# A change to a kernel

A Trainium2 kernel in raw Bass. Each change is traced through the code before it is run; then its result is given, and at the end why.

## The inputs

From the reference program:

~~~python
kernel_name = 'mk_vit_tower_d4_tok_img768_r4_ed808c'
~~~

The reference program's inputs, by name, type and shape:

~~~text
x: float32 [32, 3, 96, 96]
L0_tok_g1: float32 [36, 768]
L0_tok_W: float32 [192, 768]
L0_tok_b: float32 [192]
L0_tok_g2: float32 [36, 192]
L0_attn_w_qkv: float32 [192, 2304]
L0_attn_scale: float32 [12]
L0_attn_w_out: float32 [768, 192]
L0_attn_b_out: float32 [192]
L0_ffn_w_fc_sh: float32 [192, 192]
L0_ffn_w_proj_sh: float32 [192, 192]
L0_ffn_w1: float32 [8, 192, 192]
L0_ffn_w2: float32 [8, 192, 192]
L0_ffn_router_w: float32 [8, 192]
L0_ffn_balance_bias: float32 [8]
L1_attn_w_qkv: float32 [192, 576]
L1_attn_w_proj: float32 [192, 192]
L1_attn_b_proj: float32 [192]
L1_ffn_in_weight: float32 [768, 192]
L1_ffn_in_bias: float32 [768]
L1_ffn_out_weight: float32 [768, 192]
L2_attn_W_attn: float32 [192, 576]
L2_attn_b_attn: float32 [576]
L2_attn_W_proj: float32 [192, 192]
L2_attn_b_proj: float32 [192]
L2_ffn_gumbel_weights: float32 [3]
L2_ffn_n1l_g: float32 [192]
L2_ffn_n1l_b: float32 [192]
L2_ffn_n1s_g: float32 [192]
L2_ffn_n1s_b: float32 [192]
L2_ffn_w_qkv: float32 [192, 576]
L2_ffn_w_proj: float32 [192, 192]
L2_ffn_b_proj: float32 [192]
L2_ffn_n2l_g: float32 [192]
L2_ffn_n2l_b: float32 [192]
L2_ffn_n2s_g: float32 [192]
L2_ffn_n2s_b: float32 [192]
L2_ffn_w_fc1: float32 [192, 768]
L2_ffn_b_fc1: float32 [768]
L2_ffn_w_fc2: float32 [768, 192]
L2_ffn_b_fc2: float32 [192]
L3_attn_in_proj_w: float32 [16, 768, 192]
L3_attn_conv_w: float32 [16, 384, 1, 4]
L3_attn_conv_b: float32 [16, 384]
L3_attn_x_proj_w: float32 [16, 80, 384]
L3_attn_dt_proj_w: float32 [16, 384, 48]
L3_attn_dt_proj_b: float32 [16, 384]
L3_attn_A_log: float32 [16, 384, 16]
L3_attn_D: float32 [16, 384]
L3_attn_out_proj_w: float32 [16, 192, 384]
L3_attn_norm_w: float32 [16, 192]
L3_attn_final_norm_w: float32 [192]
L3_ffn_enc_w: float32 [192, 64]
L3_ffn_enc_b: float32 [64]
L3_ffn_sw_w: float32 [64, 8]
L3_ffn_sw_b: float32 [8]
L3_ffn_w1: float32 [8, 192, 64]
L3_ffn_b1: float32 [8, 64]
L3_ffn_w2: float32 [8, 64, 192]
L3_ffn_b2: float32 [8, 192]
~~~

## The kernel

This version passes the check below. Parts that the changes do not touch are left out, as marked.

~~~python
from contextlib import ExitStack
import numpy as np
import concourse.bass as bass
from concourse import mybir
F32 = mybir.dt.float32
BF16 = mybir.dt.bfloat16
ALU = mybir.AluOpType
ACT = mybir.ActivationFunctionType
AX = mybir.AxisListType
B = 32
N = 36
C = 192
T = B * N
CP = 96
KC = C // CP
IMG = 3
TW = IMG * N
NT = -(-B // IMG)
TP = NT * TW
CH = 384
NCH = T // CH
HALF = T // 2
Q4 = T // 4
# ... lines 24 to 29 left out
DI = 384
JC = DI // 128
ST = 16
DR = 48
# ... lines 34 to 36 left out
        self.sem = nc.alloc_semaphore(name)
        self.base = 0
        self.total = 0
    def at(self, n):
        return n + self.base
# ... lines 42 to 51 left out
def after_first(n):
    return not isinstance(n, int) or n > 0
def bc(ap, shape):
    return ap.broadcast_to(shape)
def build(nc, a, out):
    ctx = ExitStack()
    sig = {}
    def S(name):
        if name not in sig:
            sig[name] = Signal(nc, name)
        return sig[name]
    def sb(stack, name, shape, dt=F32):
        return stack.enter_context(nc.sbuf_tensor(name, shape, dt))
    with ctx:
        h = sb(ctx, "h", [CP, KC, TP])
        xn = sb(ctx, "xn", [CP, KC, TP])
        ones_mean = sb(ctx, "ones_mean", [128, 128])
        ident = sb(ctx, "ident", [128, 128])
        ident_bf = sb(ctx, "ident_bf", [TW, TW], BF16)
        eps = sb(ctx, "eps", [128, 2])
        ones_row = sb(ctx, "ones_row", [1, 128])
        ps = ctx.enter_context(nc.psum_tensor("ps", [128, 8, 512], F32))
        def loaded(group):
            return S("loaded_" + group)
        NB = T // 128
# ... lines 77 to 454 left out
        def project(group, src, weight, bias, dst, res, width=CH):
# ... lines 456 to 504 left out
        def patch_embedding():
            with ExitStack() as st:
# ... lines 507 to 520 left out
                squared, gained, summed, ms_made, root, inv = (S("tok_squared"), S("tok_gained"), S("tok_summed"),
                                                              S("tok_ms"), S("tok_root"), S("tok_inv"))
                embedded, y_done, y_squared, y_gained = S("tok_embedded"), S("tok_y"), S("tok_y_squared"), S("tok_y_gained")
                with nc.Block() as block:
# ... lines 525 to 532 left out
                    def _(act):
# ... lines 534 to 537 left out
                        act.activation(s1[:, :], ps[:CP, 6, :B], ACT.Sqrt, bias=eps[:CP, 1:2],
                                       scale=C / (N * 768.0)).then_inc(root.sem, 1)
# ... lines 540 to 542 left out
                        act.activation(s2[:, :], ps[:CP, 7, :B], ACT.Sqrt, bias=eps[:CP, 1:2],
                                       scale=1.0 / N).then_inc(root.sem, 1)
# ... lines 545 to 632 left out
        def route(name, group, top_n, logits, balance, comb_t):
            tiles = T // 128
            pad = 8 - top_n
            with ExitStack() as st:
# ... lines 637 to 643 left out
                made, scored, stepped, combined, turned = (S("route_logits"), S("route_scored"), S("route_stepped"),
# ... lines 645 to 715 left out
        def l0_ffn():
            with ExitStack() as st:
# ... lines 718 to 725 left out
                hid = sb(st, "moe_hid", [CP, 2, KC, CH])
# ... lines 727 to 739 left out
                hidden, relued, shared_out, weighted, summed, added = (
                    S("moe_hidden"), S("moe_relued"), S("moe_rc_made"), S("moe_weighted"), S("moe_summed"), S("moe_added"))
                with nc.Block() as block:
                    @block.tensor
                    def _(pe):
                        pe.wait_ge(loaded("moe").sem, loaded("moe").total)
                        def first(c, e):
# ... lines 747 to 817 left out
        def gelu_mlp(group, x, chunks, width, variants, bias1, bias2, res, dst, hs):
            hidden, gelued, summed, added, partly = (S("mlp_hidden"), S("mlp_gelued"), S("mlp_summed"), S("mlp_added"),
# ... lines 820 to 824 left out
            with nc.Block() as block:
                @block.tensor
                def _(pe):
                    pe.wait_ge(loaded(group).sem, loaded(group).total)
                    def chunk(c):
                        cols = bass.ds(c * width + col0, width)
# ... lines 831 to 867 left out
                def _(dve):
                    def chunk(c):
                        dve.wait_ge(summed.sem, summed.at(c + 1))
                        cols = bass.ds(c * width + col0, width)
# ... lines 872 to 991 left out
        def l3_ffn():
            R = 64
            with ExitStack() as st:
# ... lines 995 to 1006 left out
                hid = sb(st, "f3_hid", [128, 4, CH])
# ... lines 1008 to 1014 left out
                with nc.Block() as block:
# ... lines 1016 to 1024 left out
                    def _(act):
                        act.wait_ge(encoded.sem, encoded.at(1))
                        act.activation(enc[:, :].rearrange("p (c t) -> p c t", c=NCH), ps[:R, 0:NCH, :CH], ACT.Identity,
                                       bias=be[:, 0:1])
# ... lines 1029 to 1035 left out
                hidden, gelued, weighted, summed, added = (S("f3_hidden"), S("f3_gelued"), S("f3_weighted"),
                                                           S("f3_summed"), S("f3_added"))
                picks = pick[:, :, :].rearrange("p (c e) r -> p c (e r)", e=2)
                with nc.Block() as block:
                    @block.tensor
                    def _(pe):
                        def chunk(c):
                            cols = bass.ds(c * CH, CH)
# ... lines 1044 to 1065 left out
                    def _(act):
                        def chunk(c):
                            for m in range(4):
# ... lines 1069 to 1072 left out
                                act.activation(g[:, m, :], ps[:, m % 2, :CH], ACT.Gelu,
                                               bias=b1[:, m:m + 1]).then_inc(gelued.sem, 1)
# ... lines 1075 to 1078 left out
                    def _(dve):
                        def chunk(c):
                            if after_first(c):
                                dve.wait_ge(summed.sem, summed.at(c))
                            for m in range(4):
                                dve.wait_ge(gelued.sem, gelued.at(4 * c + m + 1))
                                dve.tensor_tensor(hid[:, m, :], g[:, m, :], ps[:, 2 + m % 2, :CH],
# ... lines 1086 to 1088 left out
                            dve.tensor_tensor(hc, hc, ps[:CP, 4:6, :CH], ALU.add).then_inc(added.sem, 1)
                        chunk(0)
                        with dve.Fori(1, NCH) as c:
                            chunk(c)
        def l3_mamba():
            SP = 2 * ST
# ... lines 1095 to 1110 stand in the diff
                w_next = sb(st, "m_w_next", [128, JC, ST + 1 + C])
# ... lines 1112 to 1119 stand in the diff
                w1p = sb(st, "m_w1p", [128, JC, Q4])
                yz = w1p
                u = sb(st, "m_u_t", [128, 2, JC, Q4])
                ndt = sb(st, "m_ndt", [128, 2, JC, Q4])
                dtu = sb(st, "m_dtu", [128, 2, JC, Q4])
                zs = sb(st, "m_zs", [128, 2, JC, Q4])
                proj = sb(st, "m_proj", [PR, 2, Q4])
# ... lines 1127 to 1133 stand in the diff
                u_made, conv0, conv, u_ready = S("m_u_made"), S("m_conv0"), S("m_conv"), S("m_u_ready")
# ... lines 1135 to 1141 stand in the diff
                def cols(q):
                    return slice(q * Q4, (q + 1) * Q4)
                def images(ap):
                    return ap.rearrange("p (b t) -> p b t", t=N)
                def wide(bank):
                    return ps[:, bank:bank + 2, :].rearrange("p b c -> p (b c)")[:, :JQ]
                def pieces(bank):
                    flat = wide(bank)
                    for j, lo, hi, first in ((0, 0, Q4, True), (1, Q4, 512, False), (1, 512, 2 * Q4, True),
                                             (2, 2 * Q4, JQ, False)):
                        yield j, flat[:, lo:hi], slice(lo - j * Q4, hi - j * Q4), first
                def started(Q):
                    return not (isinstance(Q, int) and Q < 0)
                class Norm:
                    @staticmethod
# ... lines 1157 to 1209 stand in the diff
                        if after_first(4 * R):
                            dve.wait_ge(sp_dve.sem, sp_dve.at(4 * R))
                        dve.wait_ge(u_made.sem, u_made.at(R + 1))
                        for j in range(JC):
                            last = dve.tensor_scalar(cv[:, j, :], wide(WB)[:, j * Q4:(j + 1) * Q4], w_mid[:, j, TAP + 3:TAP + 4],
                                                     w_mid[:, j, TAP + 4:TAP + 5], ALU.mult, ALU.add)
                        last.then_inc(conv0.sem, 1)
                    @staticmethod
                    def tap(dve, R, s):
                        if s == 1:
                            dve.wait_ge(conv0.sem, conv0.at(R + 1))
                        else:
                            dve.wait_ge(conv.sem, conv.at(3 * R + s - 1))
                        for j in range(JC):
                            o = images(cv[:, j, :])[:, :, s:]
                            last = dve.scalar_tensor_tensor(o, images(wide(WB)[:, j * Q4:(j + 1) * Q4])[:, :, :N - s],
# ... lines 1226 to 1246 stand in the diff
                        last.then_inc(proj_made.sem, 1)
                    @staticmethod
                    def copy_proj(act, P, q):
                        act.wait_ge(proj_made.sem, proj_made.at(P + 1))
# ... lines 1251 to 1256 stand in the diff
                        pe.wait_ge(proj_copied.sem, proj_copied.at(P + 1))
                        for j, o, t, first in pieces(WB):
                            last = pe.matmul(o, w_dt[:, j * 128:(j + 1) * 128], proj[:DR, q % 2, t], start=first, stop=True,
# ... lines 1260 to 1275 stand in the diff
                        act.activation(w1p[:, :, :], eu[:, :, :], ACT.Identity, bias=1.0).then_inc(sp_act.sem, 1)
                    @staticmethod
                    def softplus_log(act, P):
                        act.wait_ge(sp_dve.sem, sp_dve.at(4 * P + 1))
                        act.activation(w1p[:, :, :], w1p[:, :, :], ACT.Ln).then_inc(sp_act.sem, 1)
                    @staticmethod
                    def rest(dve, P):
                        dve.wait_ge(sp_act.sem, sp_act.at(5 * P + 4))
                        dve.scalar_tensor_tensor(eu[:, :, :], w1p[:, :, :], 1.0, eu[:, :, :], ALU.subtract,
                                                 ALU.subtract).then_inc(sp_dve.sem, 1)
                    @staticmethod
                    def relu_and_log(dve, P):
                        dve.wait_ge(sp_act.sem, sp_act.at(5 * P + 5))
                        dve.scalar_tensor_tensor(cv[:, :, :], cv[:, :, :], 0.0, w1p[:, :, :], ALU.max,
                                                 ALU.add).then_inc(sp_dve.sem, 1)
                    @staticmethod
                    def minus_dt(dve, P, q):
                        dve.wait_ge(sp_dve.sem, sp_dve.at(4 * P + 2))
                        if after_first(P - 1):
                            dve.wait_ge(decayed.sem, decayed.at(ST * (P - 1)))
# ... lines 1296 to 1304 left out
                    def spread_rows(sp, P, q):
# ... lines 1306 to 1311 left out
                        if P >= 2:
                            sp.wait_ge(driven_pool.sem, driven_pool.at(NDP * (P - 1)))
                            sp.wait_ge(driven_dve.sem, driven_dve.at(NDD * (P - 1)))
                        sp.dma_start(bcs[:, q % 2, 0:ST, :], bc(bc_rows[q % 2, 0:ST, :].unsqueeze(0), [128, ST, Q4])
                                     ).then_inc(b_spread.sem, 16)
                        if P >= 2:
                            sp.wait_ge(read_out.sem, read_out.at(ST * (P - 1)))
                        sp.dma_start(bcs[:, q % 2, ST:SP, :], bc(bc_rows[q % 2, ST:SP, :].unsqueeze(0), [128, ST, Q4])
                                     ).then_inc(c_spread.sem, 16)
                def set_a(act, l, Q):
                    act.wait_ge(w_scan.sem, w_scan.at(16 * (l + 1)))
                    if after_first(Q):
                        act.wait_ge(decayed.sem, decayed.at(ST * Q))
                    act.activation(a_pos[:, :, :], w_next[:, :, :ST], ACT.Exp).then_inc(a_set.sem, 1)
                def set_d(act, l, Q):
                    if after_first(Q):
                        act.wait_ge(y_summed.sem, y_summed.at(ST * (Q - 1) + 1))
# ... lines 1329 to 1331 left out
                def set_w(act, l, Q):
                    if after_first(Q):
                        act.wait_ge(out_made.sem, out_made.at(Q))
                    act.activation(w_now[:, :, :], w_next[:, :, ST + 1:], ACT.Copy).then_inc(w_set.sem, 1)
                def decays(act, Q, q, n, l):
                    if n == 0:
                        act.wait_ge(sp_dve.sem, sp_dve.at(4 * Q + 3))
                        act.wait_ge(a_set.sem, a_set.at(l + 1))
                    if after_first(ST * Q + n - 1):
                        act.wait_ge(scanned.sem, scanned.at(ST * Q + n - 1))
                    for j in range(JC):
                        d = images(wide(DECAY + 2 * (n % 2))[:, j * Q4:(j + 1) * Q4])
# ... lines 1344 to 1356 stand in the diff
                    pool.wait_ge(b_spread.sem, b_spread.at(16 * (Q + 1)))
                    if after_first(ST * (Q - 1) + n + 1):
                        pool.wait_ge(y_summed.sem, y_summed.at(ST * (Q - 1) + n + 1))
                    pool.tensor_tensor(hid[:, n, :, :], dtu[:, q % 2, :, :], bc(bcs[:, q % 2, n:n + 1, :], [128, JC, Q4]),
                                       ALU.mult).then_inc(driven_pool.sem, 1)
                def scan(dve, Q, q, n):
                    dve.wait_ge(decayed.sem, decayed.at(ST * Q + n + 1))
                    if n in DRIVE_DVE:
                        dve.wait_ge(driven_dve.sem, driven_dve.at(NDD * Q + DRIVE_DVE.index(n) + 1))
                    else:
                        dve.wait_ge(driven_pool.sem, driven_pool.at(NDP * Q + DRIVE_POOL.index(n) + 1))
                    v = hid[:, n, :, :].rearrange("p j t -> p (j t)")
                    dve.tensor_tensor_scan(v, wide(DECAY + 2 * (n % 2)), v, 0.0, ALU.mult, ALU.add).then_inc(scanned.sem, 1)
                def read(pool, Q, q, n):
                    pool.wait_ge(scanned.sem, scanned.at(ST * Q + n + 1))
                    if n == 0:
                        pool.wait_ge(c_spread.sem, c_spread.at(16 * (Q + 1)))
                    pool.tensor_tensor(hid[:, n, :, :], hid[:, n, :, :], bc(bcs[:, q % 2, ST + n:ST + n + 1, :], [128, JC, Q4]),
                                       ALU.mult).then_inc(read_out.sem, 1)
                def skip_y(pe, Q, q, l):
                    pe.wait_ge(u_ready.sem, u_ready.at(Q + 1))
                    pe.wait_ge(d_set.sem, d_set.at(l + 1))
                    if after_first(Q):
                        pe.wait_ge(gated.sem, gated.at(Q))
                    for j, o, t, first in pieces(YB):
                        pe.matmul(o, diag_d[:, j, :], u[:, q % 2, j, t], start=first, stop=False, skip_group_check=True)
                def sum_y(pe, Q, q, n):
                    pe.wait_ge(read_out.sem, read_out.at(ST * Q + n + 1))
                    v = hid[:, n, :, :].rearrange("p j t -> p (j t)")
                    for lo, hi in ((0, 512), (512, JQ)):
                        last = pe.matmul(wide(YB)[:, lo:hi], ident[:, :], v[:, lo:hi], start=False, stop=n == ST - 1,
                                         skip_group_check=True)
                    last.then_inc(y_summed.sem, 1)
                def gate(dve, Q, q):
                    dve.wait_ge(y_summed.sem, y_summed.at(ST * (Q + 1)))
                    dve.wait_ge(z_ready.sem, z_ready.at(Q + 1))
                    if after_first(Q):
                        dve.wait_ge(out_made.sem, out_made.at(Q))
                    dve.tensor_tensor(yz[:, :, :], zs[:, q % 2, :, :], wide(YB).rearrange("p (j t) -> p j t", j=JC),
                                      ALU.mult).then_inc(gated.sem, 1)
                def out_proj(pe, Q, l, more):
                    pe.wait_ge(gated.sem, gated.at(Q + 1))
                    pe.wait_ge(w_set.sem, w_set.at(l + 1))
                    if more:
                        pe.wait_ge(sp_act.sem, sp_act.at(5 * (Q + 2) + 1))
                    for m in range(KC):
                        for j in range(JC):
                            last = pe.matmul(ps[:CP, WB + m, :Q4], w_now[:, j, m * CP:(m + 1) * CP], yz[:, j, :],
                                             start=j == 0, stop=j == JC - 1)
                    last.then_inc(out_made.sem, 1)
                def add_out(dve, Q, q):
                    dve.wait_ge(out_made.sem, out_made.at(Q + 1))
                    dve.tensor_tensor(x[:, :, cols(q)], x[:, :, cols(q)], ps[:CP, WB:WB + 2, :Q4], ALU.add).then_inc(added.sem, 1)
                with nc.Block() as block:
                    @block.sync
# ... lines 1412 to 1419 stand in the diff
                            sp.dma_start(w_mid[:, :, :], a["m_w_mid"][l]).then_inc(w_mid_got.sem, 16)
                            sp.dma_start(w_dt[:, :], a["m_w_dt"][l]).then_inc(w_mid_got.sem, 16)
                        def scan_weights(l):
                            if l:
                                sp.wait_ge(a_set.sem, a_set.at(l))
                                sp.wait_ge(d_set.sem, d_set.at(l))
                                sp.wait_ge(w_set.sem, w_set.at(l))
                            sp.dma_start(w_next[:, :, :], a["m_w_scan"][l]).then_inc(w_scan.sem, 16)
                        def layer(l, last):
                            Q = 4 * l
                            Prepare.spread_rows(sp, Q + 1, 1)
                            if not last:
                                scan_weights(l + 1)
                            Prepare.spread_rows(sp, Q + 2, 2)
                            if not last:
                                in_weights(l + 1)
# ... lines 1436 to 1445 stand in the diff
                            layer(l, l == LAYERS - 1)
                    @block.gpsimd
                    def _(pool):
                        def layer(l, last):
                            for q in range(4):
# ... lines 1451 to 1465 stand in the diff
                        layer(0, False)
                        with pool.Fori(1, LAYERS - 1) as l:
                            layer(l, False)
                        layer(LAYERS - 1, True)
                        for n in range(ST - LAG, ST):
                            read(pool, QUARTERS - 1, 3, n)
                    @block.tensor
                    def _(pe):
                        def layer(l, last):
                            for q in range(4):
                                Q, P, p = 4 * l + q, 4 * l + q + 1, (q + 1) % 4
                                before = started(Q - 1)
                                more = not (last and q == 3)
# ... lines 1479 to 1519 stand in the diff
                        layer(LAYERS - 1, True)
                        for n in range(13, ST):
                            sum_y(pe, QUARTERS - 1, 3, n)
                        out_proj(pe, QUARTERS - 1, LAYERS - 1, False)
                    @block.scalar
                    def _(act):
                        def layer(l, last):
                            for q in range(4):
                                Q, P, p = 4 * l + q, 4 * l + q + 1, (q + 1) % 4
                                more = not (last and q == 3)
                                norm = not (last and q >= 2)
                                if q == 0:
                                    set_a(act, l, Q)
                                decays(act, Q, q, 0, l)
# ... lines 1534 to 1574 stand in the diff
                        layer(LAYERS - 1, True)
                    @block.vector
                    def _(dve):
                        def layer(l, last):
                            for q in range(4):
                                Q, P, p = 4 * l + q, 4 * l + q + 1, (q + 1) % 4
                                before = started(Q - 1)
# ... lines 1582 to 1608 stand in the diff
                            Norm.scale(dve, R, R, 0)
                            Prepare.tap0(dve, R, 0)
                            for s in range(1, 4):
                                Prepare.tap(dve, R, s)
                            if R == 0:
                                Prepare.rest(dve, 0)
# ... lines 1615 to 1620 stand in the diff
                        layer(LAYERS - 1, True)
                        gate(dve, QUARTERS - 1, 3)
                        add_out(dve, QUARTERS - 1, 3)
            with ExitStack() as st:
                fw = sb(st, "final_w", [CP, KC])
                sq = sb(st, "fin_sq", [CP, KC, T])
                std = sb(st, "fin_std", [CP, T])
                fsq, fms, fstd, finv = S("fin_squared"), S("fin_ms"), S("fin_std_made"), S("fin_steps")
                with nc.Block() as block:
                    @block.sync
                    def _(sp):
                        sp.dma_start(fw[:, :], a["final_w"]).then_inc(loaded("final").counted(16), 16)
                    @block.scalar
                    def _(act):
                        act.activation(sq[:, :, :], xn[:, :, :T], ACT.Square).then_inc(fsq.sem, 1)
                        act.wait_ge(fms.sem, fms.at(1))
                        act.activation(std[:, :].rearrange("p (c t) -> p c t", c=NCH), ps[:CP, 0:NCH, :CH], ACT.Sqrt,
                                       bias=eps[:CP, 0:1]).then_inc(fstd.sem, 1)
# ... lines 1639 to 1688 left out
def layouts(i):
# ... lines 1690 to 1752 left out
    proj = i["L3_attn_x_proj_w"].transpose(0, 2, 1)
# ... lines 1754 to 1779 left out
~~~

## The check

Each version is built for the chip and then run in the instruction-level simulator with its race detector on. The run must end, and the outputs must be finite and agree with the reference within bounds. A version can fail by a data race, a semaphore race, a deadlock, NaN or inf, wrong values, a read of memory that it has not written, or a refusal by the build. The simulator fills memory that was never written with NaN and refuses most reads of bytes that still belong to an earlier tile. The race detector takes semaphore waits and drains, with what follows from them, as order. Queue order serves between TensorE's matmuls and transposes, except in the row-tile case below; on another engine it does not order a compute instruction's write after an earlier compute instruction's read, whatever the distance. It also counts as data races, when nothing orders them, two engines on one PSUM bank and 32-partition quadrant, reads included; two matmuls from different row tiles of one tiling mode into one bank and quadrant; and two Pool instructions in which different Q7 cores both read or both write the same 16 partitions, the cores being counted from each operand's start partition. A wait on an engine's compute instruction covers its earlier compute instructions. Most reads of SBUF or PSUM bytes last written under another tensor's name are refused, padding included.

## Change 1, to the kernel above

~~~diff
--- before.py
+++ after.py
@@ -1095,16 +1095,19 @@
             PR = DR + SP
             TAP = PR
             JQ = JC * Q4
-            DRIVE_DVE = (1, 2, 3, 10, 11)
+            DRIVE_DVE = (0, 1, 4, 9, 10, 11, 15)
+            ROW_BANK = {0: 1, 1: 0, 9: 1, 10: 1, 11: 1, 15: 0}
+            ROWS = tuple(ROW_BANK)
             DRIVE_POOL = tuple(n for n in range(ST) if n not in DRIVE_DVE)
             NDD, NDP = len(DRIVE_DVE), len(DRIVE_POOL)
-            LEAD, LAG = 3, 2
+            LEAD, LAG = 4, 1
             DECAY, YB, WB = 0, 4, 6
             QUARTERS = 4 * LAYERS
             x = xn
             layer_norm(h, xn, "ln8")
             with ExitStack() as st:
-                w_in = sb(st, "m_w_in", [CP, KC, 2 * DI])
+                w_in = sb(st, "m_w_in", [CP, KC, DI])
+                w_gate = sb(st, "m_w_gate", [CP, KC, DI])
                 w_norm = sb(st, "m_w_norm", [CP, LAYERS, KC])
                 w_mid = sb(st, "m_w_mid", [128, JC, PR + 6])
                 w_dt = sb(st, "m_w_dt", [DR, DI])
@@ -1112,8 +1115,7 @@
                 w_now = sb(st, "m_w_now", [128, JC, C])
                 diag_d = sb(st, "m_diag_d", [128, JC, 128])
                 a_pos = sb(st, "m_a_pos", [128, JC, ST])
-                rs = sb(st, "m_rs", [CP, Q4])
-                hn = sb(st, "m_hn", [CP, KC, Q4])
+                hn = sb(st, "m_hn", [CP, 2, KC, Q4])
                 sq = hn
                 cv = sb(st, "m_cv", [128, JC, Q4])
                 eu = sb(st, "m_eu", [128, JC, Q4])
@@ -1127,7 +1129,8 @@
                 bcs = sb(st, "m_bcs", [128, 2, 2 * ST, Q4])
                 hid = sb(st, "m_hid", [128, ST, JC, Q4])
                 bc_rows = nc.dram_tensor("bc_rows", [2, SP, Q4], F32, kind="Internal").ap()
-                w_in_got, w_mid_got, w_norm_got = S("m_w_in_got"), S("m_w_mid_got"), S("m_w_norm_got")
+                w_in_got, w_gate_got, w_mid_got, w_norm_got = (S("m_w_in_got"), S("m_w_gate_got"), S("m_w_mid_got"),
+                                                              S("m_w_norm_got"))
                 w_scan, w_set, a_set, d_set = S("m_w_scan"), S("m_w_set"), S("m_a_set"), S("m_d_set")
                 cleared = S("m_cleared")
                 squared, ms, rstd, normed = S("m_squared"), S("m_ms"), S("m_rstd"), S("m_normed")
@@ -1135,7 +1138,7 @@
                 z_made, z_ready = S("m_z_made"), S("m_z_ready")
                 proj_made, proj_copied, dt_made, sp_act, sp_dve = (S("m_proj_made"), S("m_proj_copied"), S("m_dt_made"),
                                                                    S("m_softplus_act"), S("m_softplus_dve"))
-                bc_out, b_spread, c_spread = S("m_bc_out"), S("m_b_spread"), S("m_c_spread")
+                bc_out, b_spread, c_spread, b_row = S("m_bc_out"), S("m_b_spread"), S("m_c_spread"), S("m_b_row")
                 decayed, driven_dve, driven_pool, scanned, read_out, y_summed = (
                     S("m_decayed"), S("m_driven_dve"), S("m_driven_pool"), S("m_scanned"), S("m_read_out"), S("m_y_summed"))
                 gated, out_made, added = S("m_gated"), S("m_out_made"), S("m_added")
@@ -1157,53 +1160,55 @@
                     def square(act, R, q):
                         if after_first(R - 3):
                             act.wait_ge(added.sem, added.at(R - 3))
-                        if after_first(R):
-                            act.wait_ge(z_made.sem, z_made.at(R))
-                        act.activation(sq[:, :, :], x[:, :, cols(q)], ACT.Square).then_inc(squared.sem, 1)
-                    @staticmethod
-                    def mean(pe, R):
+                        if after_first(R - 1):
+                            act.wait_ge(z_made.sem, z_made.at(R - 1))
+                        act.activation(sq[:, q % 2, :, :], x[:, :, cols(q)], ACT.Square).then_inc(squared.sem, 1)
+                    @staticmethod
+                    def mean(pe, R, q):
                         pe.wait_ge(squared.sem, squared.at(R + 1))
                         if after_first(R):
                             pe.wait_ge(sp_act.sem, sp_act.at(5 * (R - 1) + 1))
                         if after_first(R - 2):
                             pe.wait_ge(added.sem, added.at(R - 2))
                         for k in range(KC):
-                            last = pe.matmul(ps[:CP, WB, :Q4], ones_mean[:CP, :CP], sq[:, k, :], start=k == 0, stop=k == KC - 1)
+                            last = pe.matmul(ps[:CP, WB, :Q4], ones_mean[:CP, :CP], sq[:, q % 2, k, :], start=k == 0, stop=k == KC - 1)
                         last.then_inc(ms.sem, 1)
                     @staticmethod
-                    def log(act, R):
+                    def log(act, R, q):
                         act.wait_ge(ms.sem, ms.at(R + 1))
-                        act.activation(rs[:, :], ps[:CP, WB, :Q4], ACT.Ln, bias=eps[:CP, 0:1]).then_inc(rstd.sem, 1)
-                    @staticmethod
-                    def exp(act, R):
+                        act.activation(hn[:, q % 2, 0, :], ps[:CP, WB, :Q4], ACT.Ln, bias=eps[:CP, 0:1]).then_inc(rstd.sem, 1)
+                    @staticmethod
+                    def exp(act, R, q):
                         act.wait_ge(rstd.sem, rstd.at(2 * R + 1))
-                        act.activation(ps[:CP, WB, :Q4], rs[:, :], ACT.Exp, scale=-0.5).then_inc(rstd.sem, 1)
+                        act.activation(ps[:CP, WB, :Q4], hn[:, q % 2, 0, :], ACT.Exp, scale=-0.5).then_inc(rstd.sem, 1)
                     @staticmethod
                     def scale(dve, R, q, l):
                         dve.wait_ge(rstd.sem, rstd.at(2 * R + 2))
                         for k in range(KC):
                             w = w_norm[:, l, k:k + 1] if isinstance(l, int) else w_norm[:, bass.ds(l, 1), k]
-                            last = dve.scalar_tensor_tensor(hn[:, k, :], x[:, k, cols(q)], w, ps[:CP, WB, :Q4],
+                            last = dve.scalar_tensor_tensor(hn[:, q % 2, k, :], x[:, k, cols(q)], w, ps[:CP, WB, :Q4],
                                                             ALU.mult, ALU.mult)
                         last.then_inc(normed.sem, 1)
                 class Prepare:
                     @staticmethod
-                    def in_proj(pe, first_column, made):
+                    def in_proj(pe, w, q, made):
                         for j, o, t, first in pieces(WB):
                             for k in range(KC):
-                                c = first_column + j * 128
-                                last = pe.matmul(o, w_in[:, k, c:c + 128], hn[:, k, t], start=first and k == 0,
+                                last = pe.matmul(o, w[:, k, j * 128:(j + 1) * 128], hn[:, q % 2, k, t], start=first and k == 0,
                                                  stop=k == KC - 1, skip_group_check=True)
                         last.then_inc(made.sem, 1)
                     @staticmethod
-                    def u_proj(pe, R, l):
+                    def u_proj(pe, R, q, l):
                         pe.wait_ge(w_in_got.sem, w_in_got.at(16 * (l + 1)))
                         pe.wait_ge(normed.sem, normed.at(R + 1))
-                        Prepare.in_proj(pe, 0, u_made)
-                    @staticmethod
-                    def z_proj(pe, P):
-                        pe.wait_ge(conv.sem, conv.at(3 * (P + 1)))
-                        Prepare.in_proj(pe, DI, z_made)
+                        if after_first(R - 1):
+                            pe.wait_ge(driven_dve.sem, driven_dve.at(NDD * (R - 2) + DRIVE_DVE.index(11) + 1))
+                        Prepare.in_proj(pe, w_in, q, u_made)
+                    @staticmethod
+                    def z_proj(pe, Q, q, l):
+                        pe.wait_ge(w_gate_got.sem, w_gate_got.at(16 * (l + 1)))
+                        pe.wait_ge(driven_dve.sem, driven_dve.at(NDD * Q + 2))
+                        Prepare.in_proj(pe, w_gate, q, z_made)
                     @staticmethod
                     def tap0(dve, R, l):
                         dve.wait_ge(w_mid_got.sem, w_mid_got.at(32 * (l + 1)))
@@ -1226,21 +1231,24 @@
                                                             w_mid[:, j, TAP + 3 - s:TAP + 4 - s], o, ALU.mult, ALU.add)
                         last.then_inc(conv.sem, 1)
                     @staticmethod
-                    def silus(act, P, q):
+                    def silu_u(act, P, q):
                         act.wait_ge(conv.sem, conv.at(3 * P + 3))
                         if after_first(P - 1):
                             act.wait_ge(sp_dve.sem, sp_dve.at(4 * (P - 1)))
                             act.wait_ge(y_summed.sem, y_summed.at(ST * (P - 2) + 1))
                         act.activation(u[:, q % 2, :, :], cv[:, :, :], ACT.Silu).then_inc(u_ready.sem, 1)
-                        act.wait_ge(z_made.sem, z_made.at(P + 1))
-                        if after_first(P - 1):
-                            act.wait_ge(gated.sem, gated.at(P - 1))
+                    @staticmethod
+                    def silu_z(act, Q, q):
+                        act.wait_ge(z_made.sem, z_made.at(Q + 1))
+                        if after_first(Q - 1):
+                            act.wait_ge(gated.sem, gated.at(Q - 1))
                         act.activation(zs[:, q % 2, :, :], wide(WB).rearrange("p (j t) -> p j t", j=JC),
                                        ACT.Silu).then_inc(z_ready.sem, 1)
                     @staticmethod
                     def mid_proj(pe, P, q):
                         pe.wait_ge(u_ready.sem, u_ready.at(P + 1))
-                        pe.wait_ge(z_ready.sem, z_ready.at(P + 1))
+                        if after_first(P):
+                            pe.wait_ge(z_ready.sem, z_ready.at(P))
                         for j in range(JC):
                             last = pe.matmul(ps[:PR, WB, :Q4], w_mid[:, j, 0:PR], u[:, q % 2, j, :],
                                              start=j == 0, stop=j == JC - 1)
@@ -1251,6 +1259,7 @@
                         if after_first(P - 1):
                             act.wait_ge(dt_made.sem, dt_made.at(P - 1))
                             act.wait_ge(bc_out.sem, bc_out.at(16 * (P - 1)))
+                            act.wait_ge(driven_dve.sem, driven_dve.at(NDD * (P - 1)))
                         act.activation(proj[:, q % 2, :], ps[:PR, WB, :Q4], ACT.Copy).then_inc(proj_copied.sem, 1)
                     @staticmethod
                     def dt_proj(pe, P, q):
@@ -1260,16 +1269,22 @@
                                              skip_group_check=True)
                         last.then_inc(dt_made.sem, 1)
                     @staticmethod
-                    def softplus_act(act, P):
+                    def softplus_in(act, P):
                         act.wait_ge(dt_made.sem, dt_made.at(P + 1))
                         for j in range(JC):
                             last = act.activation(cv[:, j, :], wide(WB)[:, j * Q4:(j + 1) * Q4], ACT.Identity,
                                                   bias=w_mid[:, j, TAP + 5:TAP + 6])
                         last.then_inc(sp_act.sem, 1)
+                    @staticmethod
+                    def softplus_abs(act, P):
                         act.wait_ge(sp_act.sem, sp_act.at(5 * P + 1))
                         act.activation(eu[:, :, :], cv[:, :, :], ACT.Abs).then_inc(sp_act.sem, 1)
+                    @staticmethod
+                    def softplus_exp(act, P):
                         act.wait_ge(sp_act.sem, sp_act.at(5 * P + 2))
                         act.activation(eu[:, :, :], eu[:, :, :], ACT.Exp, scale=-1.0).then_inc(sp_act.sem, 1)
+                    @staticmethod
+                    def softplus_one(act, P):
                         act.wait_ge(sp_act.sem, sp_act.at(5 * P + 3))
                         if after_first(P - 1):
                             act.wait_ge(out_made.sem, out_made.at(P - 1))
@@ -1344,13 +1359,38 @@
                         last = act.activation(d[:, :, 1:], images(ndt[:, q % 2, j, :])[:, :, 1:], ACT.Exp,
                                               scale=a_pos[:, j, n:n + 1])
                     last.then_inc(decayed.sem, 1)
+                def spread_row(pe, Q, q, n):
+                    pe.wait_ge(proj_copied.sem, proj_copied.at(Q + 1))
+                    if n == 9:
+                        if after_first(Q):
+                            pe.wait_ge(added.sem, added.at(Q))
+                        else:
+                            pe.wait_ge(sp_act.sem, sp_act.at(5 * (Q + 1) + 1))
+                    if n in (10, 11):
+                        pe.wait_ge(driven_dve.sem, driven_dve.at(NDD * Q + DRIVE_DVE.index(n)))
+                    if n == 15:
+                        pe.wait_ge(conv.sem, conv.at(3 * (min(Q + 3, QUARTERS) if isinstance(Q, int) else Q + 3)))
+                    if n == 0:
+                        if after_first(Q):
+                            pe.wait_ge(driven_dve.sem, driven_dve.at(NDD * (Q - 1) + DRIVE_DVE.index(11) + 1))
+                        else:
+                            pe.wait_ge(conv.sem, conv.at(6))
+                    if n == 1 and after_first(Q):
+                        pe.wait_ge(driven_dve.sem, driven_dve.at(NDD * Q))
+                    row = DR + n
+                    pe.matmul(ps[:, WB + ROW_BANK[n], :Q4], bc(ident[:PR, row:row + 1], [PR, 128]), proj[:, q % 2, :],
+                              start=True, stop=True).then_inc(b_row.sem, 1)
                 def drive_dve(dve, Q, q, n):
-                    i = DRIVE_DVE.index(n)
                     dve.wait_ge(sp_dve.sem, sp_dve.at(4 * Q + 4))
                     if after_first(ST * (Q - 1) + n + 1):
                         dve.wait_ge(y_summed.sem, y_summed.at(ST * (Q - 1) + n + 1))
-                    dve.wait_ge(b_spread.sem, b_spread.at(16 * (Q + 1)))
-                    dve.tensor_tensor(hid[:, n, :, :], dtu[:, q % 2, :, :], bc(bcs[:, q % 2, n:n + 1, :], [128, JC, Q4]),
+                    if n in ROWS:
+                        dve.wait_ge(b_row.sem, b_row.at(len(ROWS) * Q + ROWS.index(n) + 1))
+                        row = ps[:, WB + ROW_BANK[n]:WB + ROW_BANK[n] + 1, :Q4]
+                    else:
+                        dve.wait_ge(b_spread.sem, b_spread.at(16 * (Q + 1)))
+                        row = bcs[:, q % 2, n:n + 1, :]
+                    dve.tensor_tensor(hid[:, n, :, :], dtu[:, q % 2, :, :], bc(row, [128, JC, Q4]),
                                       ALU.mult).then_inc(driven_dve.sem, 1)
                 def drive_pool(pool, Q, q, n):
                     pool.wait_ge(sp_dve.sem, sp_dve.at(4 * Q + 4))
@@ -1412,8 +1452,12 @@
                     def _(sp):
                         def in_weights(l):
                             if l:
+                                sp.wait_ge(u_made.sem, u_made.at(4 * l))
+                            sp.dma_start(w_in[:, :, :], a["m_w_in"][l][:, :, :DI]).then_inc(w_in_got.sem, 16)
+                        def gate_weights(l):
+                            if l:
                                 sp.wait_ge(z_made.sem, z_made.at(4 * l))
-                            sp.dma_start(w_in[:, :, :], a["m_w_in"][l]).then_inc(w_in_got.sem, 16)
+                            sp.dma_start(w_gate[:, :, :], a["m_w_in"][l][:, :, DI:]).then_inc(w_gate_got.sem, 16)
                         def mid_weights(l):
                             if l:
                                 sp.wait_ge(sp_act.sem, sp_act.at(20 * l - 4))
@@ -1436,10 +1480,12 @@
                             Prepare.spread_rows(sp, Q + 3, 3)
                             if not last:
                                 mid_weights(l + 1)
+                                gate_weights(l + 1)
                                 Prepare.spread_rows(sp, Q + 4, 0)
                         sp.dma_start(w_norm[:, :, :], a["m_w_norm"]).then_inc(w_norm_got.sem, 16)
                         in_weights(0)
                         mid_weights(0)
+                        gate_weights(0)
                         scan_weights(0)
                         Prepare.spread_rows(sp, 0, 0)
                         for l in range(LAYERS):
@@ -1451,15 +1497,15 @@
                                 Q, P, p = 4 * l + q, 4 * l + q + 1, (q + 1) % 4
                                 more = not (last and q == 3)
                                 for n in range(ST):
-                                    if n >= LAG:
-                                        read(pool, Q, q, n - LAG)
-                                    elif started(Q - 1):
-                                        read(pool, Q - 1, (q - 1) % 4, ST + n - LAG)
                                     m = n + LEAD
                                     if m < ST and m in DRIVE_POOL:
                                         drive_pool(pool, Q, q, m)
                                     if m >= ST and more and m - ST in DRIVE_POOL:
                                         drive_pool(pool, P, p, m - ST)
+                                    if n >= LAG:
+                                        read(pool, Q, q, n - LAG)
+                                    elif started(Q - 1):
+                                        read(pool, Q - 1, (q - 1) % 4, ST + n - LAG)
                         for n in range(LEAD):
                             if n in DRIVE_POOL:
                                 drive_pool(pool, 0, 0, n)
@@ -1479,41 +1525,48 @@
                                 norm = not (last and q >= 2)
                                 if before:
                                     sum_y(pe, Q - 1, (q - 1) % 4, 13)
+                                    sum_y(pe, Q - 1, (q - 1) % 4, 14)
+                                Prepare.z_proj(pe, Q, q, l)
                                 if before:
-                                    sum_y(pe, Q - 1, (q - 1) % 4, 14)
                                     sum_y(pe, Q - 1, (q - 1) % 4, 15)
                                 if more:
-                                    Prepare.z_proj(pe, P)
+                                    Prepare.mid_proj(pe, P, p)
+                                    Prepare.dt_proj(pe, P, p)
                                 skip_y(pe, Q, q, l)
                                 sum_y(pe, Q, q, 0)
-                                if more:
-                                    Prepare.mid_proj(pe, P, p)
-                                sum_y(pe, Q, q, 1)
-                                if more:
-                                    Prepare.dt_proj(pe, P, p)
-                                sum_y(pe, Q, q, 2)
                                 if before:
                                     out_proj(pe, Q - 1, l if q else l - 1, more)
+                                sum_y(pe, Q, q, 1)
+                                sum_y(pe, Q, q, 2)
+                                if norm:
+                                    Norm.mean(pe, Q + 2, (q + 2) % 4)
+                                spread_row(pe, Q, q, 9)
                                 sum_y(pe, Q, q, 3)
+                                spread_row(pe, Q, q, 10)
                                 sum_y(pe, Q, q, 4)
-                                if norm:
-                                    Norm.mean(pe, Q + 2)
+                                spread_row(pe, Q, q, 11)
                                 sum_y(pe, Q, q, 5)
                                 sum_y(pe, Q, q, 6)
-                                sum_y(pe, Q, q, 7)
-                                sum_y(pe, Q, q, 8)
                                 if norm:
-                                    Prepare.u_proj(pe, Q + 2, l + 1 if q >= 2 else l)
-                                for n in range(9, 13):
+                                    Prepare.u_proj(pe, Q + 2, (q + 2) % 4, l + 1 if q >= 2 else l)
+                                for n in range(7, 11):
                                     sum_y(pe, Q, q, n)
+                                spread_row(pe, Q, q, 15)
+                                if more:
+                                    spread_row(pe, P, p, 0)
+                                sum_y(pe, Q, q, 11)
+                                if more:
+                                    spread_row(pe, P, p, 1)
+                                sum_y(pe, Q, q, 12)
                         pe.wait_ge(cleared.sem, cleared.at(1))
-                        Norm.mean(pe, 0)
-                        Prepare.u_proj(pe, 0, 0)
-                        Prepare.z_proj(pe, 0)
+                        Norm.mean(pe, 0, 0)
+                        Prepare.u_proj(pe, 0, 0, 0)
                         Prepare.mid_proj(pe, 0, 0)
                         Prepare.dt_proj(pe, 0, 0)
-                        Norm.mean(pe, 1)
-                        Prepare.u_proj(pe, 1, 0)
+                        Norm.mean(pe, 1, 1)
+                        Prepare.u_proj(pe, 1, 1, 0)
+                        spread_row(pe, 0, 0, 0)
+                        spread_row(pe, 0, 0, 1)
                         layer(0, False)
                         with pe.Fori(1, LAYERS - 1) as l:
                             layer(l, False)
@@ -1534,41 +1587,48 @@
                                 decays(act, Q, q, 1, l)
                                 if q == 0:
                                     set_d(act, l, Q)
-                                for n in range(2, 6):
-                                    decays(act, Q, q, n, l)
+                                decays(act, Q, q, 2, l)
                                 if more:
-                                    Prepare.silus(act, P, p)
+                                    Prepare.silu_u(act, P, p)
+                                Prepare.silu_z(act, Q, q)
+                                decays(act, Q, q, 3, l)
+                                if more:
+                                    Prepare.copy_proj(act, P, p)
+                                decays(act, Q, q, 4, l)
+                                if norm:
+                                    Norm.square(act, Q + 2, (q + 2) % 4)
+                                decays(act, Q, q, 5, l)
+                                if more:
+                                    Prepare.softplus_in(act, P)
+                                    Prepare.softplus_abs(act, P)
                                 decays(act, Q, q, 6, l)
                                 if more:
-                                    Prepare.copy_proj(act, P, p)
+                                    Prepare.softplus_exp(act, P)
+                                    Prepare.softplus_one(act, P)
                                 decays(act, Q, q, 7, l)
-                                if more:
-                                    Prepare.softplus_act(act, P)
-                                decays(act, Q, q, 8, l)
                                 if q == 0:
                                     set_w(act, l, Q)
-                                if norm:
-                                    Norm.square(act, Q + 2, (q + 2) % 4)
-                                decays(act, Q, q, 9, l)
+                                decays(act, Q, q, 8, l)
                                 if more:
                                     Prepare.softplus_log(act, P)
                                 if norm:
-                                    Norm.log(act, Q + 2)
-                                decays(act, Q, q, 10, l)
-                                if norm:
-                                    Norm.exp(act, Q + 2)
-                                for n in range(11, ST):
+                                    Norm.log(act, Q + 2, (q + 2) % 4)
+                                    Norm.exp(act, Q + 2, (q + 2) % 4)
+                                for n in range(9, ST):
                                     decays(act, Q, q, n, l)
                         Norm.square(act, 0, 0)
-                        Norm.log(act, 0)
-                        Norm.exp(act, 0)
-                        Prepare.silus(act, 0, 0)
+                        Norm.log(act, 0, 0)
+                        Norm.exp(act, 0, 0)
+                        Prepare.silu_u(act, 0, 0)
                         Prepare.copy_proj(act, 0, 0)
-                        Prepare.softplus_act(act, 0)
+                        Prepare.softplus_in(act, 0)
+                        Prepare.softplus_abs(act, 0)
+                        Prepare.softplus_exp(act, 0)
+                        Prepare.softplus_one(act, 0)
                         Norm.square(act, 1, 1)
                         Prepare.softplus_log(act, 0)
-                        Norm.log(act, 1)
-                        Norm.exp(act, 1)
+                        Norm.log(act, 1, 1)
+                        Norm.exp(act, 1, 1)
                         layer(0, False)
                         with act.Fori(1, LAYERS - 1) as l:
                             layer(l, False)
@@ -1582,27 +1642,37 @@
                                 more = not (last and q == 3)
                                 norm = not (last and q >= 2)
                                 for n in range(ST):
-                                    if n + 1 in DRIVE_DVE:
-                                        drive_dve(dve, Q, q, n + 1)
+                                    if n == 3:
+                                        drive_dve(dve, Q, q, 4)
                                     scan(dve, Q, q, n)
-                                    if n == 3 and before:
+                                    if n == 2 and before:
                                         gate(dve, Q - 1, (q - 1) % 4)
-                                    if n == 8 and before:
+                                    if n == 5 and before:
                                         add_out(dve, Q - 1, (q - 1) % 4)
+                                    if n == 6:
+                                        if more:
+                                            Prepare.rest(dve, P)
+                                        drive_dve(dve, Q, q, 9)
+                                    if n == 7:
+                                        drive_dve(dve, Q, q, 10)
+                                    if n == 8:
+                                        if more:
+                                            Prepare.relu_and_log(dve, P)
+                                        drive_dve(dve, Q, q, 11)
+                                        if norm:
+                                            Norm.scale(dve, Q + 2, (q + 2) % 4, l + 1 if q >= 2 else l)
                                     if n == 9 and more:
-                                        Prepare.rest(dve, P)
-                                    if n == 10 and more:
-                                        Prepare.relu_and_log(dve, P)
-                                    if n == 11 and more:
                                         Prepare.minus_dt(dve, P, p)
-                                    if n == 11 and norm:
-                                        Norm.scale(dve, Q + 2, (q + 2) % 4, l + 1 if q >= 2 else l)
-                                    if n == 11 and more:
                                         Prepare.dt_u(dve, P, p)
-                                    if n == 12 and norm:
+                                    if n == 10 and norm:
                                         Prepare.tap0(dve, Q + 2, l + 1 if q >= 2 else l)
-                                    if n > 12 and norm:
-                                        Prepare.tap(dve, Q + 2, n - 12)
+                                    if 11 <= n <= 13 and norm:
+                                        Prepare.tap(dve, Q + 2, n - 10)
+                                    if n == 14:
+                                        drive_dve(dve, Q, q, 15)
+                                    if n == 15 and more:
+                                        drive_dve(dve, P, p, 0)
+                                        drive_dve(dve, P, p, 1)
                         dve.memset(ps[:, DECAY:DECAY + 4, :], 0.0).then_inc(cleared.sem, 1)
                         dve.wait_ge(w_norm_got.sem, w_norm_got.at(16))
                         for R in range(2):
@@ -1615,6 +1685,8 @@
                                 Prepare.relu_and_log(dve, 0)
                                 Prepare.minus_dt(dve, 0, 0)
                                 Prepare.dt_u(dve, 0, 0)
+                        drive_dve(dve, 0, 0, 0)
+                        drive_dve(dve, 0, 0, 1)
                         layer(0, False)
                         with dve.Fori(1, LAYERS - 1) as l:
                             layer(l, False)
~~~

### Trace

1. The hunks, in order.
- Constants: `DRIVE_DVE` becomes (0,1,4,9,10,11,15), so NDD=7 and NDP=9. `ROW_BANK` and `ROWS` are new, LEAD is 4 and LAG is 1.
- `w_in` is halved and `w_gate` added. `rs` is removed, and `hn` gains a two-slot dimension.
- Signals `m_w_gate_got` and `m_b_row` are new.
- Norm: two slots of `hn`, with `square` waiting on `z_made.at(R - 1)`. `u_proj` and `z_proj` change weights and waits.
- `silus` splits into `silu_u` and `silu_z`. `mid_proj` waits on `z_ready.at(P)`, and `copy_proj` gains a `driven_dve` wait.
- softplus is split into four. `spread_row` is new and writes PSUM bank 6 or 7, and `drive_dve` reads it.
- sync splits the weight loads. gpsimd puts drives before reads.
- The tensor, scalar and vector schedules are reordered; `z_proj` moves from quarter P ahead of time into quarter Q itself.

2. Space and operand legality. The weights total the same. `hn` grows by 2·288·4 = 2304 bytes and `rs` gives back 1152, so the growth is 1152 bytes per partition; the total cannot be formed from the printed lines. In `drive_dve` the inputs are `dtu` (SBUF) and one PSUM row, and the Trainium skill's PSUM page allows VectorE one PSUM tensor input. `spread_row` writes 288 fp32 columns, 1152 bytes, within one 2 KiB bank. Both operands span PR=48+32=80 partitions from 0. `ident` is made outside the change, and `proj` is written by `copy_proj`, which `proj_copied.at(Q + 1)` covers.

3. The count of `b_row`. Does PE issue the rows in `ROWS` order (0,1,9,10,11,15)? The prologue gives 0 and 1 of quarter 0; each quarter gives 9, 10, 11, 15, then 0 and 1 of P. For Q=0, row 9 needs `6*0 + 2 + 1 = 3`, the third increment. DVE drives 4 at n=3, 9 at 6, 10 at 7, 11 at 8, 15 at 14, then P's 0 and 1 at 15, the index order of `DRIVE_DVE`. The counts agree.

4. Row banks, middle trip (Q=8). Row 9 goes to bank 7 after `added.at(8)`, which is add_out(7). Row 10 waits `driven_dve` 56+4, so drive 9 has read bank 7; row 11 waits 56+5. `u_proj(10)` rewrites both banks after `NDD*8 + 6`, drive 11, and after `normed`, so `scale` has read bank 6. Row 15 takes bank 6 after `conv.at(33)`, the last tap of R=10. Row 0 of quarter 9 takes bank 7 after drive 11, behind that same conv wait on PE. Row 1 of quarter 9 takes bank 6 after `driven_dve.at(63)`, drive 15. `z_proj(9)` waits 63+2, both drives. Every overwrite in this trip is held.

5. First trip. `spread_row(pe, 0, 0, 0)` waits `conv.at(6)`, both prologue tap chains; `z_proj(0)` waits two drives. `mid_proj(0)` skips `z_ready`, yet its `u_ready.at(1)` follows the third tap of R=0, and nothing else holds bank 6. `mean(1)` waits `sp_act.at(1)`. Row 9 of quarter 0 waits `sp_act.at(6)`. No gap appears here.

6. The `hn` slots. `square(R)` overwrites slot R%2, last read by u_proj(R-2) and z_proj(R-2). `z_made.at(R - 1)` counts z_proj 0 to R-2, and u_proj precedes it on PE. `log` overwrites its own slot after `ms`; `scale` overwrites after `rstd.at(2 * R + 2)`. These are held by semaphores, not by queue order.

7. Could the schedules cross? ACT needs z_proj(Q) by `silu_z`, after decay 2; PE issues it once drives 0 and 1 of Q are done, at the end of the previous quarter. `softplus_one` needs out_proj(Q-1), which needs gate(Q-1) after scan 2 and `softplus_in`, issued earlier on ACT. `rest` is after scan 6, while `softplus_exp` and `softplus_one` follow decay 6. `softplus_log` after decay 8 needs `rest`; `relu_and_log` after scan 8 needs that log. Drive 10 at n=7 needs row 10, after sum_y 3; read 3 comes at Pool's n=4. No cycle appears.

8. Who protects the z result in banks 6 and 7? `z_proj(Q)` writes `wide(WB)`, and `silu_z(Q)` reads it on ACT. In a usual quarter the next PE write there is `mid_proj(P)`, guarded by `z_ready.at(P)`, with P=Q+1, meaning `silu_z(Q)` has ended. But that guard stands under `if more:`, and `more = not (last and q == 3)`.

9. Last trip, l=LAYERS-1, q=3, Q=QUARTERS-1, `more` false. PE's order becomes: sum_y 13 and 14 of Q-1, `z_proj(Q)`, sum_y 15 of Q-1, `skip_y(Q)`, `sum_y(Q, 0)`, then `out_proj(pe, Q - 1, l, False)`. The last writes `ps[:CP, WB + m, :Q4]` for m=0,1: banks 6 and 7, quadrants 0 to 2, where `silu_z(Q)` reads all 128 partitions of the same banks.

10. Does some other wait carry `silu_z(Q)` to PE? Taken one at a time:
- `skip_y` waits `u_ready.at(Q + 1)`: silu_u(Q), from the previous quarter; `d_set`: set in this layer's q=0; `gated.at(Q)`: gate(Q-1).
- gate(Q-1) waits `y_summed.at(16*Q)`, `z_ready.at((Q - 1) + 1)`, that is count Q, and `out_made.at(Q-1)`. Count Q is reached by silu_z(Q-1); silu_z(Q) is count Q+1.
- gate(Q-1) follows scan 2 on DVE, which waits `decayed.at(16*Q + 3)`: decay 2.
- ACT's order is decays 0, 1, 2, then `silu_z(Q)`, then decay 3. A wait on decay 2 covers what came before it; `silu_z(Q)` comes after.
- `sum_y(Q, 0)` waits `read_out.at(16*Q + 1)`; Pool's read 0 needs scan 0 only, and the drive before it, m=5, needs no decay.
- `out_proj` itself waits `gated.at(Q)` and `w_set.at(l + 1)`; its `sp_act` wait is under `if more:`, and is off here.
None reaches `silu_z(Q)`. The first possible carrier is decay 3, through scan 3 and `sum_y(Q, 3)`, after out_proj on PE.

11. Consequence. PE's write in `out_proj(Q-1)` is unordered with ACT's read in `silu_z(Q)`: the same bytes, banks and quadrants. The PSUM page of the Trainium skill says a TensorE write against a ScalarE read of one bank and quadrant is a collision, which hardware does not arbitrate. z of the final quarter could also be overwritten, giving wrong values, but the missing order exists whatever the timing.

12. Remaining places, briefly. Row 9 in the last quarter waits `added.at(Q)`; row 15 at q=2 and 3 uses `min(Q + 3, QUARTERS)`, so its wait can be met. The final `out_proj(QUARTERS-1)` waits a gate that itself waits `z_ready.at(Q + 1)`. The weight loads wait on `u_made` and `z_made` of all four earlier quarters.

13. Weighing. One fault was found: moving `z_proj` into its own quarter left the last quarter's `silu_z` guarded only inside the `if more:` branch. It is present on every schedule and comes before any value reaches the final comparison. The forecast is a data race on PSUM banks 6 and 7 in the last quarter of the last layer.

Verdict before the run: it fails with a data race (chance of passing: 5 in 100).

### Result

The version failed with a data race.

~~~text
PsumBankConflict: PSUM bank conflict (core 0): PE WRITE(ps) and the earlier Activation READ(ps) both use PSUM bank 6, partitions 0-31, and nothing orders them: the earlier instruction is Activation instruction #4754 and engine PE is only synchronized with Activation instructions through #4753.
Prior Instruction I-9299 : ACT Activation wait:S[m_gated]>=62 out=[dt.float32@m_zs_set+864:[[1728, 128], [1, 864]]] in=[dt.float32@ps_set+3072:[[4096, 128], [1, 864]], 0, 1, 0] func=ActivationFunctionType.Silu  update:S[m_z_ready]++1
Current Instruction I-7844 :  PE Matmult wait:S[m_w_set]>=16 out=[dt.float32@ps_set+3072:[[4096, 96], [1, 288]]] in=[dt.float32@m_w1p_set:[[864, 128], [1, 288]], dt.float32@m_w_now_set:[[576, 128], [1, 96]]] start_tensor_calc=True stop_tensor_calc=False tile_size=(128, 128) tile_position=(0, 0) 
~~~

## Trying a fix

Steps 9 and 10 hold. `m_gated` >= 62 marks the Activation read as `silu_z(63)`; `m_w_set` >= 16 marks the PE write as `out_proj(62)`, `more` false. PE must await `z_ready.at(Q + 1)` there; inside `out_proj`, the closing call would need another count.

~~~diff
--- before.py
+++ after.py
@@ -1536,4 +1536,6 @@
                                 sum_y(pe, Q, q, 0)
                                 if before:
+                                    if not more:
+                                        pe.wait_ge(z_ready.sem, z_ready.at(Q + 1))
                                     out_proj(pe, Q - 1, l if q else l - 1, more)
                                 sum_y(pe, Q, q, 1)
~~~

The wait orders both bank writes of `out_proj(62)` after `silu_z(63)`. It should not deadlock: `silu_z` needs `z_proj(63)`, already issued on PE, `gated.at(62)`, and decays 0 to 2, which need scans no later than scan 0 of quarter 63. Its count, 64, is the last one made. No memory is added. The later row writes follow `added.at(Q)` or drives. Some risk remains in the final quarter's tail and numerical comparison, which the stopped run had not reached. Chance of passing: 91 in 100.

The patched version passed the check.

The run confirms that the patched version orders `out_proj(62)` after `silu_z(63)` and hits no deadlock or second fault; it was not run on a chip. The patch cures the fault. The wait acts in one trip, the last quarter of the last layer. It removes the racing overlap, and PE's later instructions in that trip also stand behind it in the queue. The try's "Steps 9 and 10 hold" is too broad: the gap that step 10 finds is there, but two of its details are wrong, as told below. The rest of the change stays, and the printed code shows no other place to mend.

## Why change 1 failed

The deciding rule, in the Trainium skill's PSUM page and in the check, is that a TensorE write and a ScalarE read of one bank and quadrant must be ordered. Before the change, the last z was made a quarter ahead, and `mid_proj` waited `z_ready.at(P + 1)` before `out_proj`; the last quarter read no z from these banks. The page says hardware does not arbitrate, so a chip could be harmed too, through an error and wrong z (not run).

The trace in hindsight. The forecast was right. Steps 8 to 10 decided it. Two details of step 10 are false, and neither changes the outcome. "Pool's read 0 needs scan 0 only" omits the `c_spread.at(16 * (Q + 1))` wait that `read` makes at n=0. The first wait on PE that carries `silu_z(Q)` is not the one of `sum_y(Q, 3)`: `spread_row` for row 9 comes before it and waits `added.at(Q)`, which `add_out(Q-1)` signals after scan 5 and so after decay 5. Both come after `out_proj(Q-1)` on PE, so the gap stands. Step 2 is also too broad in giving `drive_dve` a PSUM row always: drive 4 is not in `ROWS` and reads `bcs` in SBUF. This breaks no operand rule. The recount of `b_row`, the `driven_dve` targets 60, 61, 62, 63 and 65, and conv 33 agrees. Step 2 left the total space open, and the build produced a program, so nothing was refused. Step 7's absence of deadlock is settled by the patched version, which passed and adds just one wait. `spread_rows`, partly left out, was not used to decide.

To carry over. When a producer moves into a later quarter and its consumer's guard sits in a block under a condition such as `if more:`, trace the trip where that condition is false and find which wait still orders the next PSUM writer after the reader on another engine.
